# A change to a kernel

A Trainium2 kernel in raw Bass. Each change is traced through the code before it is run; then its result is given, and at the end why.

## The inputs

From the reference program:

~~~python
kernel_name = 'mk_gps_d4_gnn_r32_4ba3d9'
~~~

The reference program's inputs, by name, type and shape:

~~~text
x: float32 [3125, 256]
src: int32 [50000]
dst: int32 [50000]
edge_attr_128: float32 [50000, 128]
edge_type_2: int32 [50000]
L0_gnn_W1: float32 [256, 256]
L0_gnn_att_src1: float32 [4, 64]
L0_gnn_att_dst1: float32 [4, 64]
L0_gnn_b1: float32 [256]
L0_gnn_W2: float32 [256, 256]
L0_gnn_att_src2: float32 [4, 64]
L0_gnn_att_dst2: float32 [4, 64]
L0_gnn_b2: float32 [256]
L0_mix_Wq: float32 [256, 256]
L0_mix_bq: float32 [256]
L0_mix_Wk: float32 [256, 256]
L0_mix_bk: float32 [256]
L0_mix_Wv: float32 [256, 256]
L0_mix_bv: float32 [256]
L0_mix_Wfc: float32 [256, 256]
L0_mix_bfc: float32 [256]
L0_ffn_gate_w: float32 [256, 8]
L0_ffn_gate_b: float32 [8]
L0_ffn_W1: float32 [8, 256, 512]
L0_ffn_b1: float32 [8, 512]
L0_ffn_W2: float32 [8, 512, 256]
L0_ffn_b2: float32 [8, 256]
L1_gnn_W1: float32 [256, 256]
L1_gnn_W2: float32 [256, 256]
L1_mix_w_qkv: float32 [256, 768]
L1_mix_b_qkv: float32 [768]
L1_mix_kln_g: float32 [32]
L1_mix_kln_b: float32 [32]
L1_mix_vln_g: float32 [32]
L1_mix_vln_b: float32 [32]
L1_mix_w1: float32 [256, 256]
L1_mix_b1: float32 [256]
L1_mix_w2: float32 [256, 256]
L1_mix_b2: float32 [256]
L1_ffn_gate_w: float32 [256, 8]
L1_ffn_gate_b: float32 [8]
L1_ffn_w1: float32 [8, 256, 1024]
L1_ffn_b1: float32 [8, 1024]
L1_ffn_w2: float32 [8, 1024, 256]
L1_ffn_b2: float32 [8, 256]
L2_gnn_Wn: float32 [256, 256]
L2_gnn_bn: float32 [256]
L2_gnn_We: float32 [256, 128]
L2_gnn_be: float32 [256]
L2_gnn_attn: float32 [1, 1, 256]
L2_mix_W_qkv: float32 [256, 384]
L2_mix_W_out: float32 [128, 256]
L2_mix_b_out: float32 [256]
L2_ffn_gate_w: float32 [256, 16]
L2_ffn_gate_b: float32 [16]
L2_ffn_w1: float32 [16, 256, 512]
L2_ffn_b1: float32 [16, 512]
L2_ffn_w2: float32 [16, 512, 256]
L2_ffn_b2: float32 [16, 256]
L2_ffn_gamma: float32 [256]
L2_ffn_beta: float32 [256]
L3_gnn_Wk: float32 [2, 256, 256]
L3_gnn_Wq: float32 [2, 256, 256]
L3_gnn_Wv: float32 [2, 256, 256]
L3_gnn_Wa: float32 [2, 256, 256]
L3_gnn_Watt: float32 [2, 32, 2, 8, 8]
L3_gnn_Wmsg: float32 [2, 32, 2, 8, 8]
L3_gnn_pri: float32 [2, 32, 2]
L3_gnn_skip: float32 [2]
L3_mix_w_qkv: float32 [1536, 256]
L3_mix_w_out: float32 [256, 512]
L3_mix_b_out: float32 [256]
L3_ffn_router_w: float32 [8, 256]
L3_ffn_w1: float32 [8, 256, 256]
L3_ffn_b1: float32 [8, 256]
L3_ffn_w2: float32 [8, 256, 256]
L3_ffn_b2: float32 [8, 256]
~~~

## The kernel

This version passes the check below. Parts that the changes do not touch are left out, as marked.

~~~python
from contextlib import ExitStack
import concourse.bass as bass
from concourse import mybir
F32 = mybir.dt.float32
BF16 = mybir.dt.bfloat16
I32 = mybir.dt.int32
U32 = mybir.dt.uint32
ALU = mybir.AluOpType
ACT = mybir.ActivationFunctionType
AX = mybir.AxisListType
N, D, E = 3125, 256, 50000
P = 125
# ... lines 13 to 15 left out
TE = 416
# ... lines 17 to 29 left out
def later(i, n=2):
    return not isinstance(i, int) or i >= n
def piped(eng, count, stages, unroll=4):
    first = -(-(max(lag for lag, _ in stages) + unroll) // unroll) * unroll
    def step(i, u):
        for lag, body in stages:
            if not isinstance(i, int) or 0 <= i - lag < count:
                body(i - lag, (u - lag) % unroll)
    for i in range(first):
        step(i, i % unroll)
    last = count // unroll * unroll
    with eng.Fori(first // unroll, last // unroll) as k:
        for u in range(unroll):
            step(unroll * k + u, u)
    for i in range(last, count + max(lag for lag, _ in stages)):
        step(i, i % unroll)
class Core:
# ... lines 47 to 49 left out
    def dram(self, name, shape, dt=F32):
        return self.nc.dram_tensor(name, shape, dt, kind="Internal").ap()
class Phase:
    def __init__(self, core, name):
        self.core, self.nc, self.name = core, core.nc, name
# ... lines 55 to 76 left out
    core.ident = keep.sb("ident", [128, 128])
    core.ones = keep.sb("ones", [128, 128])
    core.tri = keep.sb("tri", [128, 128])
    core.low = keep.sb("low", [128, 128])
    core.iota = keep.sb("iota", [128, 128])
    core.iotap = keep.sb("iotap", [128, 1])
    core.minusp = keep.sb("minusp", [128, 1])
# ... lines 84 to 99 left out
def sort_edges(core, keep):
    ins = core.ins
    core.e_src = keep.sb("e_src", [128, TE], I32)
    core.e_srct = keep.sb("e_srct", [128, TE], I32)
    core.e_row = keep.sb("e_row", [128, TE])
    core.e_minusrow = keep.sb("e_minusrow", [128, TE])
    core.e_loc = keep.sb("e_loc", [128, TE])
    core.e_first = keep.sb("e_first", [128, TE])
    core.t_dst = keep.sb("t_dst", [104, 4])
    core.t_open = keep.sb("t_open", [104, 4])
    core.e_ee = keep.sb("e_ee", [128, TE])
    core.e_blk = keep.sb("e_blk", [1, TE], I32)
    core.locrow = core.dram("locrow", (TE * 128,))
    core.locrow16 = core.dram("locrow16", (TE * 128,), BF16)
    core.resets = core.dram("resets", (2, TE, 128))
    core.chain = core.dram("chain", (3, 2 * TE))
# ... lines 116 to 122 left out
    with Phase(core, "prep") as keep2:
        dstc = keep2.sb("dst", [P, ER])
        hic = keep2.sb("hi", [P, ER])
        loc = keep2.sb("lo", [P, ER])
# ... lines 127 to 141 left out
        with Phase(core, "digits") as ph:
# ... lines 143 to 193 left out
            def _(act):
                for i in range(2):
                    act.wait_ge(turned, i + 1)
                    act.copy(rowsb[:, i, :, :], pt[:, :, :]).then_inc(rows_out, 1)
# ... lines 198 to 219 left out
        with Phase(core, "count") as ph:
# ... lines 221 to 223 left out
            total = ph.sb("total", [P, NT])
# ... lines 225 to 237 left out
            def _(pe):
# ... lines 239 to 249 left out
                pe.matmul(ph_b[:, :], core.tri[0:P, 0:P], total[:, :], start=True, stop=True)
                pe.matmul(ph_c[:, :], core.ones[0:P, 0:P], total[:, :], start=True, stop=True).then_inc(ranked, 1)
            @block.vector
            def _(v):
# ... lines 254 to 264 left out
                v.tensor_copy(total[:, :], ph_t[:, :]).then_inc(copied, 1)
# ... lines 266 to 276 left out
        with Phase(core, "place") as ph:
# ... lines 278 to 286 left out
            stage = ph.sb("stage", [P, 4, G, 4], I32)
# ... lines 288 to 300 left out
            def _(sp):
                def load(g, b):
                    if later(g):
# ... lines 304 to 309 left out
            def _(pe):
# ... lines 311 to 321 left out
                piped(pe, NGU, [(0, count), (1, look)])
            @block.vector
            def _(v):
# ... lines 325 to 328 left out
                def hots(g, b):
                    v.wait_ge(rows_in[b % 2], 32 * (g // 2 + 1) if isinstance(g, int) else 16 * (g - b % 2 + 2))
                    if later(g, 4):
# ... lines 332 to 346 left out
                def run_on(j):
                    def body(g, b):
# ... lines 349 to 352 left out
                        if j or later(g, 1):
# ... lines 354 to 358 left out
                def score(g, b):
                    v.wait_ge(attr_in[b % 2], 16 * (g // 2 + 1) if isinstance(g, int) else 8 * (g - b % 2 + 2))
# ... lines 361 to 367 left out
                def place(g, b):
# ... lines 369 to 375 left out
                    if later(g, 4):
                        v.wait_ge(scat[b], G * 16 * (g // 4) if isinstance(g, int) else G * 4 * (g - b))
                    v.tensor_copy(pos[:, b, :], posf2[:, :])
                    v.tensor_copy(stage[:, b, :, 0:3], rec[:, bass.ds(g * G, G), 0:3])
                    v.tensor_scalar(stage[:, b, :, 3].bitcast(F32), ee[:, b, :], wea[:, 128:129], None, ALU.add)
                    v.drain()
                    v.sem_inc(placed, 1)
                piped(v, NGU, [(0, hots), (1, score), (2, place)] + [s for j in range(G) for s in (same(j), run_on(j))] + [(0, ranks)])
# ... lines 384 to 391 left out
            def _(gp):
                gp.iota(io[:, :], [[1, TE]], 0, 0, allow_small_or_imprecise_dtypes=True).then_inc(counted, 1)
                def scatter(g, b):
                    gp.wait_ge(placed, g + 1)
                    gp.nop(nofuse=True)
                    for j in range(G):
                        gp.indirect_dma_start(recs, bass.IndirectOffsetOnAxis(ap=pos[:, b, j:j + 1].bitcast(U32), axis=0),
                                              stage[:, b, j, :], None).then_inc(scat[b], 16)
# ... lines 400 to 402 left out
    with Phase(core, "cols") as ph:
        R, J = 104, 4
# ... lines 405 to 533 left out
def edge_pass(core, name, kind, H, CT, acc, refs, crow, table, idx, look=None):
    nc = core.nc
    NCH, R, HT = TE // CT, CT * H, CT // 2
    NB = 8 if kind == "ee" else 4
    NM = 2 if kind == "hgt" else 4
    W = table.shape[1]
    F = D if kind == "hgt" else 0
    X = F + D
    WO = D + H + (H if kind == "gat" else 0)
    QT = 1 if kind == "ee" else CT // 4
    LT = BF16 if kind == "gat" else F32
    with Phase(core, name) as ph:
        ix = ph.sb("ix", [128, 2 * NB, CT], I32)
        g = ph.sb("g", [128, NB, CT, max(F + WO, W)])
        here = ph.sb("here", [128, 2, CT, P + 1])
        stage = ph.sb("stage", [P + 1, 2, CT, WO])
# ... lines 550 to 558 left out
        if kind != "ee":
            hot = ph.sb("hot", [128, 2, CT * 128], LT)
            found = ph.psum("found", [128, 2, 512])
        if kind == "gat":
# ... lines 563 to 565 left out
        if kind == "ee":
            ex = ph.sb("ex", [128, 2, CT])
        s_ix, s_parts = ph.sem("ix"), ph.sem("parts")
        s_g = [ph.sem(f"g{b}") for b in range(NB)]
        s_loc = [ph.sem(f"loc{b}") for b in range(2)]
        s_mask = [ph.sem(f"mask{b}") for b in range(NM)]
        s_kept = [ph.sem(f"kept{b}") for b in range(4)]
        s_hot, s_found, s_prod, s_raw, s_rows, s_top, s_back, s_x, s_ex, s_msg, s_here, s_out, s_staged, s_added = (
            ph.sem(n) for n in ("hot", "found", "prod", "raw", "rows", "top", "back", "x", "ex", "msg", "here", "out", "staged", "added"))
        block = ph.block()
        def every(k, b, n, per):
            return per * (k // n + 1) if isinstance(k, int) else per // n * (k - b % n + n)
        @block.gpsimd
        def _(gp):
            def indices(k, b):
                gp.tensor_copy(ix[:, b, :], idx[:, bass.ds(k * CT, CT)]).then_inc(s_ix, 1)
            def gather(k, b):
                if later(k, NB):
                    gp.wait_ge(s_out, CT * (k - NB + 1))
                gp.wait_ge(s_ix, k + 1)
                gp.nop(nofuse=True)
                for j in range(CT):
                    gp.indirect_dma_start(g[:, b % NB, j, 0:W], None, table,
                                          bass.IndirectOffsetOnAxis(ap=ix[:, b, j:j + 1].bitcast(U32), axis=0)).then_inc(s_g[b % NB], 16)
            piped(gp, NCH, [(0, indices), (1, gather)], 2 * NB)
        @block.sync
        def _(sp):
            def load_masks(k, b):
                if later(k, NM):
                    sp.wait_ge(s_top, k - NM + 1)
                    sp.nop(nofuse=True)
                for i in range(2):
                    sp.dma_start(masks[:, b % NM, i, :], core.resets[i, bass.ds(k * CT, CT), :].unsqueeze(1).to_broadcast([CT, H, 128])
                                 ).then_inc(s_mask[b % NM], 16)
            def load_locs(k, b):
                if later(k):
                    sp.wait_ge(s_found, k - 1)
                    sp.nop(nofuse=True)
                sp.dma_start(hot[:, b % 2, :], (core.locrow16 if kind == "gat" else core.locrow)[bass.ds(k * CT * 128, CT * 128)].partition_broadcast(128)).then_inc(s_loc[b % 2], 16)
            def keep(h):
                def body(k, b):
                    sp.wait_ge(s_staged, CT * k + HT * (h + 1))
                    sp.dma_start(crow[bass.ds(k * CT + h * HT, HT), :].unsqueeze(0), stage[P:P + 1, b % 2, h * HT:h * HT + HT, 0:D + H]).then_inc(s_kept[h + 2 * (b % 2)], 16)
                return body
            if kind == "hgt":
                piped(sp, NCH, [(0, load_locs), (0, load_masks), (3, keep(0)), (3, keep(1))])
            else:
                piped(sp, NCH, [(0, load_masks)] + ([(1, load_locs)] if kind == "gat" else []) + [(4, keep(0)), (4, keep(1))])
            for q in range(4):
                sp.wait_ge(s_kept[q], 8 * NCH)
        @block.tensor
        def _(pe):
            def find(k, b):
                pe.wait_ge(s_hot, k + 1)
                if isinstance(k, int) and k == 0:
                    pe.wait_ge(s_parts, 1)
                if later(k):
                    pe.wait_ge(s_raw, k - 1)
                for j in range(CT):
                    if j % 4 == 0:
                        blks = blocks_of(core, mybir.EngineType.PE, k * CT + j, 4)
                    mm = pe.matmul(found[:, b % 2, j * 3 * H:(j + 1) * 3 * H], hot[0:P, b % 2, 128 * j:128 * j + 128],
                                   parts[:, bass.ds(blks[j % 4], 1), :, :].rearrange("p o h s -> p (o h s)"), start=True, stop=True)
                mm.then_inc(s_found, 1)
            asked = [None] * CT
            def whose(k, b):
                asked[:] = blocks_of(core, mybir.EngineType.PE, k * CT, CT)
            def queries(k, b):
                blks = list(asked)
                pe.wait_ge(s_hot, k + 1)
                if later(k, 1):
                    pe.wait_ge(s_prod, k)
                for h in range(2):
                    for j in range(HT):
                        mm = pe.matmul(found[:, h, j * D:j * D + D], hot[0:P, b % 2, 128 * (h * HT + j):128 * (h * HT + j) + 128],
                                       look[:, bass.ds(blks[h * HT + j], 1), :].rearrange("p o c -> p (o c)"), start=True, stop=True)
                mm.then_inc(s_found, 1)
            def turn(k, b):
                pe.wait_ge(s_raw, k + 1)
                if later(k, 1):
                    pe.wait_ge(s_top, k)
                pe.transpose(rows[:, 0:128], raw[:, b % 2, :, :].rearrange("p t h -> p (t h)"), core.ident[:, :]).then_inc(s_rows, 1)
            def turn_back(k, b):
                pe.wait_ge(s_top, k + 1)
                if later(k, 1):
                    pe.wait_ge(s_x, k)
                pe.nop(nofuse=True)
                pe.transpose(back[:, 0:R], top[:, b % 2, :], core.ident[0:R, 0:R]).then_inc(s_back, 1)
            def total(h):
                def body(k, b):
                    if h == 0:
                        pe.wait_ge(s_here, QT * (k + 1))
                        if kind != "ee":
# ... lines 659 to 671 stand in the diff
        def _(act):
            def one_hot(k, b):
                act.wait_ge(s_loc[b % 2], every(k, b, 2, 16))
                act.activation(hot[:, b % 2, :], hot[:, b % 2, :], ACT.Abs, bias=core.minusp[:, 0:1])
                act.drain()
                act.activation(hot[:, b % 2, :], hot[:, b % 2, :], ACT.Relu, bias=core.ones[:, 0:1], scale=-1.0).then_inc(s_hot, 1)
            def rows_here(k, b):
                if later(k):
                    act.wait_ge(s_out, CT * (k - 1))
                for t in range(CT):
                    act.activation(here[:, b % 2, t, :], core.iota[:, 0:P + 1], ACT.Abs, bias=core.e_minusrow[:, bass.ds(k * CT + t, 1)])
                act.drain()
                act.activation(here[:, b % 2, :, :], here[:, b % 2, :, :], ACT.Relu, bias=core.ones[:, 0:1], scale=-1.0).then_inc(s_here, 1)
            def exponent(k, b):
                act.wait_ge(s_x, k + 1)
                to = ex[:, b % 2, :].unsqueeze(2) if kind == "ee" else g[:, b, :, X:X + H]
# ... lines 688 to 693 stand in the diff
                    for t in range(h * HT, h * HT + HT):
                        act.wait_ge(s_out, CT * k + t + 1)
                        act.copy(stage[:, b % 2, t, :], out[:, t % 4, 0:WO]).then_inc(s_staged, 1)
                return body
            if kind == "gat":
                piped(act, NCH, [(3, take(0)), (2, exponent), (3, take(1)), (0, one_hot)], NB)
            elif kind == "hgt":
                piped(act, NCH, [(3, take(0)), (3, take(1)), (2, exponent), (0, one_hot), (1, rows_here)], NB)
            else:
                piped(act, NCH, [(1, take(0)), (0, exponent), (1, take(1))], NB)
        @block.vector
        def _(v):
            if kind == "gat":
                v.tensor_copy(parts[:, :, :, 0], look)
                v.drain()
                v.tensor_tensor(left[:, 0, :, :], look, parts[:, :, :, 0], ALU.subtract)
                v.drain()
                v.tensor_copy(parts[:, :, :, 1], left[:, 0, :, :])
                v.drain()
                v.tensor_tensor(left[:, 1, :, :], left[:, 0, :, :], parts[:, :, :, 1], ALU.subtract)
                v.drain()
                v.tensor_copy(parts[:, :, :, 2], left[:, 1, :, :]).then_inc(s_parts, 1)
            v.memset(acc[:, :, 0:WO], 0.0)
            v.drain()
            def score(k, b):
                v.wait_ge(s_g[b], every(k, b, NB, 16 * CT))
                if later(k):
                    v.wait_ge(s_back, k - 1)
                    v.wait_ge(s_x, k - 1)
                r = raw[:, b % 2, :, :]
                if kind == "gat":
                    v.wait_ge(s_found, k + 1)
                    v.tensor_reduce(sums[:, :, :], found[:, b % 2, 0:3 * R].rearrange("p (t h s) -> p t h s", h=H, s=3), AX.X, ALU.add)
                    v.drain()
                    v.tensor_tensor(sums[:, :, :], sums[:, :, :], g[:, b, :, D:D + H], ALU.add)
                    v.drain()
                    v.scalar_tensor_tensor(out=r, in0=sums[:, :, :], scalar=0.2, in1=sums[:, :, :], op0=ALU.mult, op1=ALU.max).then_inc(s_raw, 1)
                elif kind == "ee":
                    e = g[:, b, :, D + 1:D + 2]
                    v.tensor_tensor(e, e, core.e_ee[:, bass.ds(k * CT, CT)].unsqueeze(2), ALU.add)
                    v.drain()
                    v.scalar_tensor_tensor(out=r, in0=e, scalar=0.01, in1=e, op0=ALU.mult, op1=ALU.max).then_inc(s_raw, 1)
                else:
                    v.wait_ge(s_found, k + 1)
                    kw = g[:, b, :, 0:D]
                    v.tensor_tensor(kw, kw, found[:, :, :].rearrange("p h (t c) -> p (h t) c", c=D), ALU.mult).then_inc(s_prod, 1)
                    v.drain()
                    v.tensor_reduce(r, g[:, b, :, 0:D].rearrange("p t (h d) -> p t h d", h=H), AX.X, ALU.add).then_inc(s_raw, 1)
            def scan(k, b):
                v.wait_ge(s_rows, k + 1)
                v.wait_ge(s_mask[b % NM], every(k, b, NM, 32))
                if later(k):
                    v.wait_ge(s_back, k - 1)
                v.tensor_tensor_scan(fwd[:, :], masks[:, b % NM, 0, :], rows[:, 0:128], -BIG, ALU.add, ALU.max)
            def scan_back(k, b):
                v.drain()
                v.tensor_tensor_scan(top[:, b % 2, ::-1], masks[:, b % NM, 1, ::-1], fwd[:, ::-1], -BIG, ALU.add, ALU.max).then_inc(s_top, 1)
            def edges_here(q):
                def body(k, b):
                    if q == 0 and later(k):
                        v.wait_ge(s_out, CT * (k - 1))
                    v.tensor_tensor(here[:, b % 2, 4 * q:4 * q + 4, :], core.iota[:, 0:P + 1].unsqueeze(1).to_broadcast([128, 4, P + 1]),
                                    core.e_row[:, bass.ds(k * CT + 4 * q, 4)].unsqueeze(2).to_broadcast([128, 4, P + 1]), ALU.is_equal
                                    ).then_inc(s_here, 1)
                return body
            def weighed_here(q):
                def body(k, b):
                    if q == 0:
                        v.wait_ge(s_ex, k + 1)
                        if later(k):
                            v.wait_ge(s_out, CT * (k - 1))
                    for t in (2 * q, 2 * q + 1):
                        ins = v.tensor_scalar(here[:, b % 2, t, :], core.iota[:, 0:P + 1], core.e_row[:, bass.ds(k * CT + t, 1)], ex[:, b % 2, t:t + 1],
                                              ALU.is_equal, ALU.mult)
                    if q == 3:
                        ins.then_inc(s_here, 1)
                return body
            def less(k, b):
                v.wait_ge(s_back, k + 1)
                if later(k):
                    v.wait_ge(s_ex, k - 1)
                if kind == "gat":
                    v.tensor_tensor(g[:, b, :, D + H:WO], backv, core.e_first[:, bass.ds(k * CT, CT)].unsqueeze(2).to_broadcast([128, CT, H]), ALU.mult)
                v.tensor_tensor(x[:, b % 2, :, :], raw[:, b % 2, :, :], backv, ALU.subtract).then_inc(s_x, 1)
                v.tensor_copy(refs[:, :, bass.ds(k, 1)].rearrange("r s o -> r (s o)"), top[:, b % 2, 0:128:127])
            def weigh(q):
                def body(k, b):
                    if q == 0:
                        v.wait_ge(s_ex, k + 1)
                    m = g[:, b, 4 * q:4 * q + 4, F:X].rearrange("p g (h d) -> p g h d", h=H)
                    v.tensor_tensor(m, m, g[:, b, 4 * q:4 * q + 4, X:X + H].unsqueeze(3).to_broadcast([128, 4, H, D // H]), ALU.mult).then_inc(s_msg, 1)
                return body
            blks = [None] * CT
            def add(t):
                def body(k, b):
# ... lines 789 to 799 stand in the diff
                piped(v, NCH, [now(score), add(4), now(scan), add(5), now(scan_back), add(6), now(edges_here(0)), add(7), now(edges_here(1)),
                               add(0), now(less), add(1), now(weigh(0)), add(2), now(weigh(1)), add(3)], NB)
            elif kind == "ee":
                piped(v, NCH, [now(score), add(4), now(scan), add(5), now(scan_back), add(6), now(less), add(7), now(weighed_here(0)), add(0),
                               now(weighed_here(1)), add(1), now(weighed_here(2)), add(2), now(weighed_here(3)), add(3)], NB)
            else:
                piped(v, NCH, [now(score), add(0), now(scan), add(1), now(scan_back), add(2), now(less), add(3), now(weigh(0))], NB)
def edge_join(core, name, H, CT, acc, refs, crow, tops):
    NCH, R, J = TE // CT, CT * H, 4
    WA = D + 2 * H
    WC = WA + (H + 1 if tops else 0)
    with Phase(core, name) as ph:
        rule = ph.sb("rule", [H, 3, 2 * TE])
        vals = ph.sb("vals", [H, 2 * TE])
        fwd = ph.sb("fwd", [H, 2 * TE])
        ref = ph.sb("ref", [H, 2 * TE + 1])
        fac = ph.sb("fac", [H, 2 * TE + 1])
        part = ph.sb("part", [104, J, WC])
        at = ph.sb("at", [104, NT, J])
        hot = ph.sb("hot", [104, 2, J, P])
        off = ph.sb("off", [104, NT])
        keep = ph.sb("keep", [P, 2])
        p_sel = ph.psum("p_sel", [H, 2, 512])
        p_fac = ph.psum("p_fac", [104, 3, J, H])
        p_out = ph.psum("p_out", [P, 2, 512])
        loaded, parts_in, sel, scaled, fac_ready, turned, hot_s, out_s, joined = (
            ph.sem(n) for n in ("loaded", "parts_in", "sel", "scaled", "fac_ready", "turned", "hot", "outs", "joined"))
        block = ph.block()
        @block.sync
        def _(sp):
            for i in range(3):
                sp.dma_start(rule[:, i, :], core.chain[i, :].partition_broadcast(H)).then_inc(loaded, 16)
            for j in range(J):
                sp.dma_start(part[:, j, 0:D + H], crow[104 * j:104 * j + 104, :]).then_inc(parts_in, 16)
        @block.tensor
        def _(pe):
            for s in range(2):
                for j in range(CT):
                    mm = pe.matmul(p_sel[:, s, j * NCH:j * NCH + NCH], core.ident[0:R, j * H:j * H + H], refs[:, s, :], start=True, stop=True)
            mm.then_inc(sel, 1)
            pe.wait_ge(fac_ready, 1)
            for i, (m, o) in enumerate(((fac, 1), (fac, 0)) + (((ref, 0),) if tops else ())):
                for j in range(J):
                    mm = pe.matmul(p_fac[:, i, j, :], m[:, 208 * j + o:208 * j + o + 207:2], core.ident[0:H, 0:H], start=True, stop=True)
            mm.then_inc(turned, 1)
            for t in range(NT):
                pe.wait_ge(hot_s, t + 1)
                if t >= 2:
                    pe.wait_ge(joined, t - 1)
                for j in range(J):
                    mm = pe.matmul(p_out[:, t % 2, 0:WC], hot[:, t % 2, j, :], part[:, j, :], start=(j == 0), stop=(j == J - 1))
                mm.then_inc(out_s, 1)
        @block.scalar
        def _(act):
            act.wait_ge(scaled, 1)
            act.activation(fac[:, 1:], fwd[:, :], ACT.Exp).then_inc(fac_ready, 1)
        @block.vector
        def _(v):
            v.memset(fac[:, 0:1], 0.0)
            v.memset(ref[:, 0:1], 0.0)
            v.tensor_scalar(off[:, :], core.iota[0:104, 0:NT], -float(P), None, ALU.mult)
            v.drain()
            v.tensor_tensor(at[:, :, :], core.t_dst[:, :].unsqueeze(1).to_broadcast([104, NT, J]), off[:, :].unsqueeze(2).to_broadcast([104, NT, J]), ALU.add)
            v.wait_ge(loaded, 48)
            v.wait_ge(sel, 1)
            for s in range(2):
                def woven(a):
                    return a.rearrange("h (k j s) -> h s j k", j=CT, s=2)[:, s, :, :]
                v.tensor_tensor(woven(vals[:, :]), p_sel[:, s, 0:TE].rearrange("h (j k) -> h j k", j=CT), woven(rule[:, 2, :]), ALU.add)
            v.drain()
            v.tensor_tensor_scan(fwd[:, :], rule[:, 0, :], vals[:, :], -BIG, ALU.add, ALU.max)
            v.drain()
            v.tensor_tensor_scan(ref[:, 2 * TE:0:-1], rule[:, 1, ::-1], fwd[:, ::-1], -BIG, ALU.add, ALU.max)
            v.drain()
            v.tensor_tensor(fwd[:, :], vals[:, :], ref[:, 1:], ALU.subtract)
            v.drain()
            v.sem_inc(scaled, 1)
            v.wait_ge(turned, 1)
            v.wait_ge(parts_in, 64)
            for j in range(J):
# ... lines 880 to 941 left out
def normalize(core, name, src, dst, G=1, gain=None):
# ... lines 943 to 1004 left out
def project(core, name, src, w, M, use, bias=None, table=None):
    mode, dst = use
    cuts = [(c, min(c + 512, M)) for c in range(0, M, 512)]
    with Phase(core, name) as ph:
# ... lines 1009 to 1019 left out
        def _(pe):
            def turn(t, b):
                pe.wait_ge(s_rows, t + 1)
                if later(t):
# ... lines 1024 to 1027 left out
            def multiply(t, b):
                pe.wait_ge(s_xt, t + 1)
                if later(t):
# ... lines 1031 to 1035 left out
            piped(pe, NT, [(0, turn), (2, multiply)])
        @block.scalar
        def _(act):
            def lay(t, b):
                act.wait_ge(s_turn, t + 1)
                if later(t, 4):
                    act.wait_ge(s_mm, t - 3)
                act.copy(xt[:, b, :, :], ptv[:, b % 2, :, :]).then_inc(s_xt, 1)
            each(act, NT, lay, 4, peel=True)
        @block.vector
        def _(v):
            def stage(t, b):
                if later(t, 4):
# ... lines 1049 to 1053 left out
            def take(t, b):
                v.wait_ge(s_mm, t + 1)
                if mode == "pass" and later(t, 4):
                    v.wait_ge(s_stored[b], 4 * (t - b) if not isinstance(t, int) else 16 * (t // 4))
                if mode == "copy" and bias is None:
# ... lines 1059 to 1073 left out
            piped(v, NT, [(0, stage), (3, take)])
# ... lines 1075 to 1133 left out
def gat(core, name, g, th, brow):
    H, CT = 4, 8
# ... lines 1136 to 1183 left out
def gram(core, name, kv, K, left, right, out, sums=None):
    C = K // 128
    W = kv.shape[2]
    with Phase(core, name) as ph:
# ... lines 1188 to 1193 left out
        def _(pe):
            def product(t, b):
                pe.wait_ge(s_st, t + 1)
                first, end = isinstance(t, int) and t == 0, isinstance(t, int) and t == NT - 1
# ... lines 1198 to 1206 left out
        def _(v):
            def take(t, b):
                if later(t, 4):
# ... lines 1210 to 1217 left out
def normed_gram(core, name, src, w, K, W, g):
    C, G, Y = K // 128, 2 * K // W, 6
    cuts = [(c, c + 512) for c in range(0, 2 * K, 512)]
    with Phase(core, name) as ph:
# ... lines 1222 to 1230 left out
        s_w, s_turn, s_xt, s_mm, s_y, s_sq, s_ve, s_sd, s_ln, s_gram = (
            ph.sem(n) for n in ("w", "turn", "xt", "mm", "y", "sq", "ve", "sd", "ln", "gram"))
# ... lines 1233 to 1262 left out
        def _(act):
            for i in range(NT + 3):
                t = i
                if t < NT:
# ... lines 1267 to 1269 left out
                    act.copy(xt[:, t % 2, :, :].rearrange("p k c -> p (k c)"), pt[:, t % 2, 0:2 * P]).then_inc(s_xt, 1)
                t = i - 1
                if 0 <= t < NT:
# ... lines 1273 to 1275 left out
                    for n, (c, d) in enumerate(cuts):
                        act.copy(y[:, t % Y, c:d], kv[:, t % 2, n, :])
# ... lines 1278 to 1382 left out
def linear_mix(core, hold, name, src, K, W, scale, kv_w, q_t, out_w, kv_b=None, q_b=None, out_b=None, prepare=None, sums=False, normed=False):
    C = K // 128
    a, cvec = hold
    with Phase(core, f"{name}_kvs") as pk:
# ... lines 1387 to 1408 left out
        else:
            with Phase(core, f"{name}_kv") as pv:
                kv = pv.sb("kv", [P, NT, 2 * K])
                with Phase(core, f"{name}_w") as pw:
                    w = weights(core, pw, "w", 2 * K, kv_w)
                    b = rowvec(core, pw, "b", 2 * K, *kv_b, parts=P) if kv_b is not None else None
                    project(core, f"{name}_project", src, w, 2 * K, ("copy", kv), bias=b)
# ... lines 1416 to 1441 left out
def renew(core, name, x, xn, mix=None, part=None, fetch=None, norm=True, onward=None, keep=None, out=None):
# ... lines 1443 to 1456 left out
    TOP = fetch["TOP"] if fetch else 0
    NB = 8
    with Phase(core, name) as ph:
# ... lines 1460 to 1464 left out
        s_turn, s_xt, s_mm, s_take, s_out = (ph.sem(n) for n in ("turn", "xt", "mm", "take", "out"))
# ... lines 1466 to 1480 left out
        if fetch:
            y = ph.sb("y", [P, NB, TOP, D])
            s_in = [ph.sem(f"in{b}") for b in range(NB)]
# ... lines 1484 to 1497 left out
        def _(sp):
# ... lines 1499 to 1504 left out
            for i in range(NT + 5):
# ... lines 1506 to 1510 left out
                if t < NT and out is not None:
                    sp.wait_ge(s_x, t + 1)
                    sp.dma_start(out[P * t:P * t + P, :], x[:, t, :]).then_inc(s_out, 16)
# ... lines 1514 to 1525 left out
            if out is not None:
                sp.wait_ge(s_out, 16 * NT)
        if fetch:
            @block.gpsimd
            def _(gp):
                for t in range(NT):
                    if t >= NB:
                        gp.wait_ge(s_x, t - NB + 1)
                    for k in range(TOP):
                        gp.indirect_dma_start(y[:, t % NB, k, :], None, fetch["ty"],
                                              bass.IndirectOffsetOnAxis(ap=fetch["pos"][:, t, k:k + 1].bitcast(U32), axis=0)).then_inc(s_in[t % NB], 16)
# ... lines 1537 to 1579 left out
        def _(act):
            if norm:
                act.wait_ge(s_eps, 1)
            for i in range(NT + 6):
                t = i
                if mix and t < NT:
# ... lines 1586 to 1588 left out
                    act.copy(xt0[:, t % 2, :, :].rearrange("p k c -> p (k c)"), pt0[:, t % B0, 0:2 * P]).then_inc(s_xt0, 1)
# ... lines 1590 to 1597 left out
                if wide and 0 <= t < NT:
# ... lines 1599 to 1601 left out
                    act.copy(xt_of(t).rearrange("p k c -> p (k c)"), pt1[:, t % 2, 0:2 * P]).then_inc(s_xt, 1)
                t = i - 6
                if passing > 512 and t >= 0:
# ... lines 1605 to 1607 left out
                    act.copy(rows[:, t % 4, 512:passing], out1[:, t % B1, 1, 0:passing - 512]).then_inc(s_half, 1)
        @block.vector
        def _(v):
# ... lines 1611 to 1620 left out
            def fetched(t):
                v.wait_ge(s_in[t % NB], 16 * TOP * (t // NB + 1))
                y0 = y[:, t % NB, 0, :]
# ... lines 1624 to 1631 left out
                if TOP == 2:
                    to = y0 if gain is not None or fetch.get("plus") else x[:, t, :]
                    ins = v.scalar_tensor_tensor(out=to, in0=y[:, t % NB, 1, :], scalar=fetch["w8"][:, t, 1:2], in1=to, op0=ALU.mult, op1=ALU.add)
# ... lines 1635 to 1652 left out
            def scaled(t):
                y0 = y[:, t % NB, 0, :]
# ... lines 1655 to 1730 left out
def moe(core, name, settle, fetch, TOP, NE, F, gate_w, gate_b, w1, b1, w2, b2, func, weigh, capacity=None):
# ... lines 1732 to 1736 left out
    with Phase(core, name) as ph:
# ... lines 1738 to 1742 left out
        with Phase(core, f"{name}_route") as pr:
# ... lines 1744 to 1749 left out
            before = pr.sb("before", [P, NT + 1, NE])
# ... lines 1751 to 1761 left out
            lo = pr.sb("lo", [P, NT, TOP])
# ... lines 1763 to 1826 left out
            with Phase(core, f"{name}_rank") as pk:
# ... lines 1828 to 1842 left out
                def _(v):
# ... lines 1844 to 1873 left out
                    v.tensor_scalar(lo[:, :, :], hi[:, :, :], ROUND, -ROUND, ALU.add, ALU.add)
                    v.drain()
                    v.tensor_copy(hi[:, :, :], lo[:, :, :])
                    v.drain()
                    v.scalar_tensor_tensor(out=lo[:, :, :], in0=hi[:, :, :], scalar=-128.0, in1=posf[:, :, :], op0=ALU.mult, op1=ALU.add)
# ... lines 1879 to 1886 left out
            with Phase(core, f"{name}_invert") as pk:
# ... lines 1888 to 1905 left out
                def _(v):
# ... lines 1907 to 1911 left out
                    for q in range(NQ):
                        at = lo[:, q * TQ:(q + 1) * TQ, :].rearrange("p t k -> p (t k)")
# ... lines 1914 to 1926 left out
        with Phase(core, f"{name}_experts") as pe_:
# ... lines 1928 to 1938 left out
            s_turn, s_xt, s_up, s_ht, s_down, s_y = (pe_.sem("turn"), pe_.sem("xt"), pe_.sem("up"),
# ... lines 1940 to 1946 left out
            def _(sp):
                def load(t, b):
                    if later(t, 4):
# ... lines 1950 to 1955 left out
            def w_in(eng, t, b):
                eng.wait_ge(s_w[b], 48 * (t // 4 + 1) if isinstance(t, int) else 12 * (t - b + 4))
            @block.gpsimd
            def _(gp):
                def gather(t, b):
                    if later(t, 4):
# ... lines 1962 to 1968 left out
            def _(pe):
                def turn(t, b):
                    pe.wait_ge(s_x[b], 16 * (t // 4 + 1) if isinstance(t, int) else 4 * (t - b + 4))
                    if later(t):
# ... lines 1973 to 1976 left out
                def up(t, b):
                    w_in(pe, t, b)
                    pe.wait_ge(s_xt, t + 1)
                    if later(t):
# ... lines 1981 to 1986 left out
                def down(t, b):
                    pe.wait_ge(s_ht, t + 1)
                    if later(t):
# ... lines 1990 to 1993 left out
                piped(pe, TT, [(0, turn), (1, up), (2, down)])
            @block.vector
            def _(v):
                def lay(t, b):
                    v.wait_ge(s_turn, t + 1)
                    if later(t):
                        v.wait_ge(s_up, t - 1)
                    v.tensor_copy(xt[:, b % 2, :, :].rearrange("p k c -> p (k c)"), px[:, b % 2, 0:256]).then_inc(s_xt, 1)
                def result(t, b):
                    v.wait_ge(s_down, t + 1)
                    if later(t, 4):
                        v.wait_ge(s_o[b], 4 * (t - b) if not isinstance(t, int) else 16 * (t // 4))
# ... lines 2006 to 2009 left out
                piped(v, TT, [(0, lay), (2, result)])
            @block.scalar
            def _(act):
                act.dma_start(b2s[:, :, :].rearrange("p e c -> p (e c)"), b2.rearrange("e c -> (e c)").partition_broadcast(128)).then_inc(s_b2, 16)
                def middle(t, b):
                    act.wait_ge(s_up, t + 1)
                    w_in(act, t, b)
                    if later(t):
# ... lines 2018 to 2025 left out
                piped(act, TT, [(0, middle), (2, put)])
# ... lines 2027 to 2035 left out
def layer0(core, hold, x, xn, s_first):
    ins = core.ins
    with Phase(core, "l0") as ph:
# ... lines 2039 to 2069 left out
        project(core, "l0_gat2_h", g, w[1], D + 8, ("copy", g), table=th)
# ... lines 2071 to 2110 left out
def layer1(core, x, xn, o):
# ... lines 2112 to 2114 left out
    with Phase(core, "l1_edges") as pe_:
# ... lines 2116 to 2131 left out
        s_ix, s_here, s_out, s_added = (pe_.sem(n) for n in ("ix_ready", "here", "out", "added"))
# ... lines 2133 to 2143 left out
        def _(gp):
            def indices(i, b):
                if later(i, RB):
                    gp.wait_ge(s_out, EG * (i - RB + 1))
# ... lines 2148 to 2154 left out
            piped(gp, NG, [(1, gather), (0, indices)], 8)
        @block.tensor
        def _(pe):
            for i in range(NG + 2):
                if i < NG:
                    pe.wait_ge(s_here, i + 1)
                    pe.wait_ge(s_g[i % RB], 16 * EG * (i // RB + 1))
                    for j in range(EG):
                        if i:
                            pe.wait_ge(s_added, EG * (i - 1) + j + 1)
                        pe.matmul(out[:, j, 0:D], here[:, i % 4, j, :], g[:, i % RB, j, :], start=True, stop=True).then_inc(s_out, 1)
# ... lines 2166 to 2235 left out
        def _(v):
            def edges_here(i):
                if i >= 4:
                    v.wait_ge(s_out, EG * (i - 3))
                v.tensor_tensor(here[:, i % 4, :, :], core.iota[:, 0:P].unsqueeze(1).to_broadcast([128, EG, P]),
                                core.e_loc[:, i * EG:i * EG + EG].unsqueeze(2).to_broadcast([128, EG, P]), ALU.is_equal).then_inc(s_here, 1)
            def add(i):
                blks = blocks_of(core, mybir.EngineType.DVE, i * EG, EG)
                for j in range(EG):
                    slot = acc[:, bass.ds(blks[j], 1), :].rearrange("p o c -> p (o c)")
                    v.wait_ge(s_out, EG * i + j + 1)
                    if i or j:
                        v.wait_ge(s_added, EG * i + j)
                    v.tensor_tensor(slot, slot, out[:, j, 0:D], ALU.add).then_inc(s_added, 1)
# ... lines 2250 to 2308 left out
            v.wait_ge(s_added, TE)
# ... lines 2310 to 2330 left out
def layer2(core, hold, x, xn, o):
    ins = core.ins
    acc, table = o["acc"], o["table"]
    CT = 8
# ... lines 2335 to 2358 left out
def open_layer3(core, hold):
# ... lines 2360 to 2364 left out
    with Phase(core, "l3_mats") as pm:
# ... lines 2366 to 2390 left out
        with Phase(core, "l3_prod") as p3:
# ... lines 2392 to 2426 left out
            def _(act):
                for n in range(1, 8, 2):
                    act.wait_ge(s_mm, n + 1)
                    act.copy(w[n // 4][:, n // 2 % 2, 512 * (n % 2):512 * (n % 2) + 512], acc[:, n, :])
# ... lines 2431 to 2433 left out
def hgt(core, name, l, x, xn, o):
    H, CT = 32, 4
    table, crow = o["table"][l], core.dram(f"{name}_crow", (TE, D + H))
    with Phase(core, name) as ph:
# ... lines 2438 to 2440 left out
        edge_pass(core, f"{name}_ep", "hgt", H, CT, acc, refs, crow, table.rearrange("n (t c) -> (n t) c", t=2), core.e_srct, look=o["q"])
# ... lines 2442 to 2446 left out
def layer3(core, hold, x, xn, o):
    ins = core.ins
    for l in range(2):
        hgt(core, f"l3_hgt{l}", l, x, xn, o)
# ... lines 2451 to 2458 left out
    core = Core(nc, ins, out)
# ... lines 2460 to 2517 left out
def lay_out(i):
# ... lines 2519 to 2534 left out
    put["L1_mix_kv_b"], put["L1_mix_q_b"] = b[256:].copy(), b[:256].copy()
# ... lines 2536 to 2553 left out
def kernel(**inputs):
# ... lines 2555 to 2558 left out
    for name, a in lay_out(inputs).items():
        arrays[f"in_{name}"] = a
        ins[name] = nc.dram_tensor(f"in_{name}", a.shape, mybir.dt.from_np(a.dtype), kind="ExternalInput").ap()
    out = nc.dram_tensor("out", (N, D), F32, kind="ExternalOutput").ap()
    build(nc, ins, out)
    return _run(nc, [arrays], core_ids=[0]).results[0]["out"]
~~~

## The check

Each version is built for the chip and then run in the instruction-level simulator with its race detector on. The run must end, and the outputs must be finite and agree with the reference within bounds. A version can fail by a data race, a semaphore race, a deadlock, NaN or inf, wrong values, a read of memory that it has not written, or a refusal by the build. The simulator fills memory that was never written with NaN and refuses most reads of bytes that still belong to an earlier tile. The race detector takes semaphore waits and drains, with what follows from them, as order. Queue order serves between TensorE's matmuls and transposes, except in the row-tile case below; on another engine it does not order a compute instruction's write after an earlier compute instruction's read, whatever the distance. It also counts as data races, when nothing orders them, two engines on one PSUM bank and 32-partition quadrant, reads included; two matmuls from different row tiles of one tiling mode into one bank and quadrant; and two Pool instructions in which different Q7 cores both read or both write the same 16 partitions, the cores being counted from each operand's start partition. A wait on an engine's compute instruction covers its earlier compute instructions. Most reads of SBUF or PSUM bytes last written under another tensor's name are refused, padding included.

## Change 1, to the kernel above

~~~diff
--- before.py
+++ after.py
@@ -659,13 +659,15 @@
                             pe.wait_ge(s_msg, QT * (k + 1))
                     for t in range(h * HT, h * HT + HT):
                         if later(k, 1) or t >= 4:
-                            pe.wait_ge(s_staged, CT * k + t - 3)
+                            pe.wait_ge(s_staged, CT * k + (t - 3 if kind == "hgt" else h * HT))
+                            if kind != "hgt":
+                                pe.wait_ge(s_added, CT * k + t - 3)
                         pe.matmul(out[:, t % 4, 0:WO], here[:, b % 2, t, :], g[:, b, t, F:F + WO], start=True, stop=True).then_inc(s_out, 1)
                 return body
             if kind == "ee":
-                piped(pe, NCH, [(0, turn), (1, total(0)), (0, turn_back), (1, total(1))], NB)
+                piped(pe, NCH, [(0, turn), (0, turn_back), (1, total(0)), (1, total(1))], NB)
             elif kind == "gat":
-                piped(pe, NCH, [(1, turn), (2, total(0)), (1, turn_back), (2, total(1)), (0, find)], NB)
+                piped(pe, NCH, [(1, turn), (2, total(0)), (1, turn_back), (0, find), (2, total(1))], NB)
             else:
                 piped(pe, NCH, [(2, total(0)), (0, whose), (1, turn), (2, total(1)), (1, turn_back), (0, queries)], NB)
         @block.scalar
@@ -688,6 +690,12 @@
                 act.activation(to, x[:, b % 2, :, :], ACT.Exp).then_inc(s_ex, 1)
             def take(h):
                 def body(k, b):
+                    if kind != "hgt":
+                        if later(k):
+                            act.wait_ge(s_kept[h + 2 * (b % 2)], every(k, b, 2, 16) - 16 if isinstance(k, int) else 8 * (k - b % 2))
+                        act.wait_ge(s_out, CT * k + HT * (h + 1))
+                        act.copy(stage[96:P + 1, b % 2, h * HT:h * HT + HT, :], out[96:P + 1, :, 0:WO]).then_inc(s_staged, HT)
+                        return
                     if later(k):
                         act.wait_ge(s_kept[h + 2 * (b % 2)], every(k, b, 2, 16) - 16 if isinstance(k, int) else 8 * (k - b % 2))
                         act.wait_ge(s_added, CT * (k - 2) + HT * (h + 1))
@@ -789,11 +797,11 @@
                     n = HT if kind != "hgt" else CT
                     if t % n == 0:
                         blks[t:t + n] = blocks_of(core, mybir.EngineType.DVE, k * CT + t, n)
-                    v.wait_ge(s_staged, CT * k + t + 1)
+                    v.wait_ge(s_staged if kind == "hgt" else s_out, CT * k + t + 1)
                     if t or later(k, 1):
                         v.wait_ge(s_added, CT * k + t)
                     slot = acc[:, bass.ds(blks[t], 1), 0:WO].rearrange("p o c -> p (o c)")
-                    v.tensor_tensor(slot, slot, stage[0:P, b % 2, t, :], ALU.add).then_inc(s_added, 1)
+                    v.tensor_tensor(slot, slot, stage[0:P, b % 2, t, :] if kind == "hgt" else out[0:P, t % 4, 0:WO], ALU.add).then_inc(s_added, 1)
                 return (2 if t >= HT and kind != "hgt" else 1), body
             now = lambda body: (0, body)
             if kind == "gat":
~~~

### Trace

1. The diff, hunk by hunk.
 - PE `total(h)`: for `gat` and `ee` the `s_staged` wait becomes `CT*k + h*HT`, and a wait `s_added >= CT*k + t - 3` is added. The buffer concerned is PSUM `out`, slots `t % 4`.
 - PE order: in `ee`, `turn_back` moves ahead of `total(0)`. In `gat`, `find` moves ahead of `total(1)`.
 - ACT `take(h)`: for `gat` and `ee`, one copy of `out[96:P+1, :, 0:WO]` into `stage[96:P+1, ...]` with `s_staged += HT`, after `s_kept` and `s_out` waits. There is no `s_added` wait.
 - DVE `add(t)`: for `gat` and `ee` it waits on `s_out` and reads `out[0:P, t % 4, 0:WO]` in place of `stage`.

2. Shapes. `CT` is 8 for `gat` (`H, CT = 4, 8`), so `HT = 4`; `ee` also needs 8, since its adds go up to `add(7)`. One half therefore fills the four slots of `out`. The declaration of `out` is left out; four matmul outputs of up to 264 fp32 suggest one bank each. The ACT copy covers partitions 96 to 125 (30 of them), four slots, `WO` columns; source and destination shapes agree. ACT may read PSUM and write SBUF. The DVE add has one PSUM input and one SBUF input, which the engine allows. Both start at partition 0.

3. Semaphore counts. After `take(0)(k)` `s_staged` is 8k+4; after `take(1)(k)` it is 8k+8. `keep(h)` waits for `CT*k + HT*(h+1)`, which matches. An increment of `HT` by a compute instruction: the Trainium skill says compute semaphores go by 1, in a short constraint list; no printed line shows the builder refusing 4. This remains a small open point.

4. Stage contents. `keep` reads only `stage[P:P+1]`, row 125, inside 96..125. DVE no longer reads `stage` in these kinds. Reuse of `stage[b % 2]` is covered by the `s_kept` wait, for example k=2, b=2: `every(2,2,2,16)-16 = 16`. No unwritten row is read.

5. Overwriting `out`. `total(0)(k)`, t=0 writes slot 0. Its previous content is chunk k-1, t=4. The readers are `add(4)(k-1)`, which brings `s_added` to 8(k-1)+5 = 8k-3, exactly the wait, and `take(1)(k-1)`, which brings `s_staged` to 8k, exactly the other wait. For t=4, `s_added >= 8k+1` is `add(0)(k)` and `s_staged >= 8k+4` is `take(0)(k)`. The PE write is ordered after both readers, so these waits close write-after-read.

6. Could the moved waits deadlock? `ee`, trip i:
 - DVE adds 4..7 of i-2 need `total(1)(i-2)`, from PE trip i-1. Its last matmul needs `s_added = 8(i-2)+4`, which is `add(3)(i-2)`, in DVE trip i-1.
 - `turn_back(i)` needs `scan_back(i)`, which sits between adds 5 and 6 of i-2.
 - `total(0)(i-1)` needs `add(7)(i-2)` and `weighed_here(3)(i-1)`, both earlier than DVE's wait for `s_ex` in `weighed_here(0)(i)`.
 - ACT `take(0)(i-1)` precedes `exponent(i)` and needs only that total.
 There is no cycle.

7. `gat`, PE trip i: `total(0)(i-2)` needs `add(7)(i-3)`, before `add(0)(i-2)` in DVE trip i-1. `find(i)` needs `one_hot(i)`, which ACT issues after `take(1)(i-3)`, and that needs `total(1)(i-3)`, from PE trip i-1. `find(i)` also needs `s_raw >= i-1`, score(i-2). `total(1)(i-2)` follows with adds up to `add(3)(i-2)`, in DVE trip i-1, after `less(i-1)` whose `turn_back(i-1)` precedes `find(i)`. No cycle here either.

8. Do ACT's read of `out` and DVE's read meet? ACT reads partitions 96..125 of all four slots. DVE reads partitions 0..124 of one slot. Both touch quadrant 3 (96..127) of the same bank. The Trainium skill's PSUM page says any two engines on one bank and quadrant at once collide, reads against reads included. An order is therefore needed between `take(h)(k)` and each `add(t)(k)` of that half.

9. Direct waits. `take(1)(k)` waits for `s_out >= 8k+8`; `add(4)(k)` waits for `s_out >= 8k+5` and `s_added >= 8k+4`. The new branch of `take` has no `s_added` wait, and `add` no longer waits for `s_staged`. What remains is indirect order.

10. Indirect order in `ee`, take before add. ACT's sequence is `take(0)(k)`, `exponent(k+1)`, `take(1)(k)`, then `take(0)(k+1)`, `exponent(k+2)`.
 - Adds 0..3 of k: DVE runs `weighed_here(0)(k+1)` first, waiting `s_ex >= k+2`; that covers `exponent(k+1)` and so `take(0)(k)`. Ordered.
 - Adds 4..7 of k: in DVE trip k+2 they precede `weighed_here(0)(k+2)`. The last exponent covered is k+1, issued before `take(1)(k)`. `score(k+2)` waits `s_back >= k+1` and `s_g`, `scan(k+2)` waits `s_rows >= k+3`, `less(k+2)` waits `s_back >= k+3`. On PE `turn(k+2)` and `turn_back(k+2)` come before `total(0)(k+1)`, the first PE instruction that waits for `take(1)(k)`. `gather(k+2)` and the masks wait for older work. Nothing covers `take(1)(k)`.

11. The other direction, adds before `take(1)(k)`: its `s_out` wait covers the matmul t=7, which waited `s_added >= 8k+4`, so only adds 0..3. `add(4)(k)` on slot 0 is unordered with `take(1)(k)`. With k=0: `s_out = 8` releases ACT, while `add(4)(0)` only needs `s_out >= 5` and `s_added >= 4`.

12. `gat`: `add(0)(k)` in DVE trip k+1 precedes `weigh(0)(k+1)`, so the last `s_ex` covered is `exponent(k)`, issued before `take(0)(k)`. `score(k+1)` covers `find(k+1)` and thus `one_hot(k+1)`, which follows only `take(1)(k-2)`. In the other direction, `take(0)(k)`'s last matmul waited `s_added >= 8k`, not `add(0)(k)`. Unordered as well.

13. Weighing. Write order, counts and stage reuse hold, and no cycle appears. The unordered ACT and DVE reads in quadrant 3 of `out`'s banks are present in both kinds and on every chunk, and the race detector counts reads. An increment of 4 being refused is a distant second. The forecast is a PSUM bank conflict between `take` and `add`.

Verdict before the run: it fails with a data race (chance of passing: 5 in 100).

### Result

The version failed with a data race.

~~~text
PsumBankConflict: PSUM bank conflict (core 0): Activation READ(l0_gat1_ep_out) and the earlier DVE READ(l0_gat1_ep_out) both use PSUM bank 0, partitions 96-127, and nothing orders them: the earlier instruction is DVE instruction #1775 and engine Activation is only synchronized with DVE instructions through #1770.
Prior Instruction I-5385 : DVE TensorTensor out=[dt.float32@l0_gat1_acc_set:R[DVE_tmp_5390][[6600, 125], [1, 264]]] in=[dt.float32@l0_gat1_acc_set:R[DVE_tmp_5390][[6600, 125], [1, 264]], dt.float32@l0_gat1_ep_out_set:[[2048, 125], [1, 264]]] op=AluOpType.add  update:S[l0_gat1_ep_added]++1
Current Instruction I-5149 : ACT TensorCopy out=[dt.float32@l0_gat1_ep_stage_set+405504:[[4224, 30], [1, 1056]]] in=[dt.float32@l0_gat1_ep_out_set+196608:[[2048, 30], [512, 4], [1, 264]]]  update:S[l0_gat1_ep_staged]+=4
~~~

## Trying a fix

Steps 8 to 12 of the trace found this: ACT I-5149 is `take`'s copy, DVE I-5385 an `add`, both reading `out` bank 0, partitions 96-127, with DVE #1775 beyond covered #1770. `take` must follow its half's adds, and `exponent` must precede `take(0)` because those adds need it.

~~~diff
--- before.py
+++ after.py
@@ -695,4 +695,5 @@
                             act.wait_ge(s_kept[h + 2 * (b % 2)], every(k, b, 2, 16) - 16 if isinstance(k, int) else 8 * (k - b % 2))
                         act.wait_ge(s_out, CT * k + HT * (h + 1))
+                        act.wait_ge(s_added, CT * k + HT * (h + 1))
                         act.copy(stage[96:P + 1, b % 2, h * HT:h * HT + HT, :], out[96:P + 1, :, 0:WO]).then_inc(s_staged, HT)
                         return
@@ -705,9 +706,9 @@
                 return body
             if kind == "gat":
-                piped(act, NCH, [(3, take(0)), (2, exponent), (3, take(1)), (0, one_hot)], NB)
+                piped(act, NCH, [(2, exponent), (3, take(0)), (3, take(1)), (0, one_hot)], NB)
             elif kind == "hgt":
                 piped(act, NCH, [(3, take(0)), (3, take(1)), (2, exponent), (0, one_hot), (1, rows_here)], NB)
             else:
-                piped(act, NCH, [(1, take(0)), (0, exponent), (1, take(1))], NB)
+                piped(act, NCH, [(0, exponent), (1, take(0)), (1, take(1))], NB)
         @block.vector
         def _(v):
~~~

`take(h)(k)` now follows all four adds of its half; the next half's adds follow matmuls that waited for its `s_staged`. The main risk is deadlock: `add(3)(k)` needs `exponent(k+1)`, now issued before `take(0)(k)`, while `add(7)(k)` precedes the need for `exponent(k+2)`. Tracing PE and DVE found no cycle in either kind. A hidden fault or the increment of `HT` remains possible, but passing is likely. Chance of passing: 86 in 100.

The patched version passed the check.

The run confirms the ACT and DVE order and completion of both reordered ACT lists; no run tested a hunk alone, and the patched version was not run on a chip. The word "must" in the plan is too strong: the rule asks only for an order between the copy and the adds, and `take` after the adds was one choice of it. The patch cures the fault, keeping the direct add and the single copy. It gives up overlap between a half's adds and its copy. PE now waits, through `s_staged`, for all four adds, which makes its per-slot `s_added` wait redundant.

## Why change 1 failed

The check supplies the rule: two engines on one PSUM bank and 32-partition quadrant need an order, reads included. Before the change only ACT read `out` there. DVE read the SBUF copy in `stage`, after `s_staged`. The Trainium skill's PSUM page reports ScalarE-read with VectorE-read raising the hardware error, with mostly wrong data, so overlapping reads on a chip would be harmed (not run).

The trace in hindsight. The forecast was right, and step 12 decided it: the printed pair fits its `gat` case, `take(0)(k)` against `add(0)(k)`. The message names only this pass, so it does not show the `ee` pair of steps 10 and 11.

Step 6 is false in one phrase: `take(0)(i-1)` "needs only that total". For `later(k)` it also waits on `s_kept[h + 2 * (b % 2)]`, as step 4 itself notes. Step 10's "Ordered" for adds 0..3 is false on the last chunk, where no `weighed_here(0)(k+1)` runs to wait for `s_ex`. Neither touches the finding.

Step 2 inferred one bank per slot from the size of the matmul outputs, since the declaration of `out` is left out. The message's stride of 2048 with 512 per slot confirms it: 512 fp32 are 2 KiB. Step 3's doubt is settled too, since `+=4` was built and ran. The deadlock reasoning of steps 6 and 7 concerns the ACT order before the repair; the passing run of the patched version, with `exponent` moved, does not settle it.

To carry over. When a change lets a second engine access a PSUM bank and quadrant, reads included, look for an order between the two engines' accesses, either by a direct wait or through other waits. A common wait on the producing matmul does not by itself order two reads.
